# A change to a kernel

A Trainium2 kernel in Tile for eight cores. Each change is traced through the code before it is run; then its result is given, and at the end why.

## The inputs

From the reference program:

~~~python
kernel_name = 'mk_macaron_d2_jaxref_r8_be6ae6'
~~~

The reference program's inputs, by name, type and shape, before any split over the cores:

~~~text
L0_attn_x: bfloat16 [16, 512, 128]
L0_attn_WQ: bfloat16 [128, 128]
L0_attn_WK: bfloat16 [128, 128]
L0_attn_WV: bfloat16 [128, 128]
L0_ffn_Wg: bfloat16 [128, 8]
L0_ffn_bg: bfloat16 [8]
L0_ffn_W1: bfloat16 [8, 128, 512]
L0_ffn_b1: bfloat16 [8, 512]
L0_ffn_W2: bfloat16 [8, 512, 128]
L0_ffn_b2: bfloat16 [8, 128]
L1_attn_W_in: bfloat16 [512, 128]
L1_attn_conv_w1: bfloat16 [256, 4]
L1_attn_conv_b1: bfloat16 [256]
L1_attn_conv_w2: bfloat16 [256, 4]
L1_attn_conv_b2: bfloat16 [256]
L1_attn_conv_gates: bfloat16 [2]
L1_attn_W_x: bfloat16 [96, 256]
L1_attn_W_dt: bfloat16 [256, 64]
L1_attn_b_dt: bfloat16 [256]
L1_attn_A_log: bfloat16 [256, 16]
L1_attn_D_param: bfloat16 [256]
L1_attn_W_out: bfloat16 [128, 256]
L1_ffn_gate_w: bfloat16 [128, 8]
L1_ffn_w1: bfloat16 [8, 128, 512]
L1_ffn_b1: bfloat16 [8, 512]
L1_ffn_w2: bfloat16 [8, 512, 128]
L1_ffn_b2: bfloat16 [8, 128]
L1_ffn_gamma: bfloat16 [128]
L1_ffn_beta: bfloat16 [128]
~~~

## The kernel

This version passes the check below. Parts that the changes do not touch are left out, as marked.

~~~python
import concourse.bass as bass
import concourse.tile as tile
from concourse import mybir
from concourse.masks import make_identity
A = mybir.AluOpType
F = mybir.ActivationFunctionType
AX = mybir.AxisListType
BF = mybir.dt.bfloat16
FH = mybir.dt.float16
F32 = mybir.dt.float32
I32 = mybir.dt.int32
U32 = mybir.dt.uint32
CAP = 2458.0
EPS = 1e-5
NEG = -1.0e30
ALL = [list(range(8))]
def input_shard_spec():
    return {"L0_attn_x": (("core_a", "core_b", "hbm"), None, None)}
def kernel(tc, ins, outs):
    from contextlib import ExitStack
    nc = tc.nc
    V, S, G, PE, SP = nc.vector, nc.scalar, nc.gpsimd, nc.tensor, nc.sync
    out = outs[0]
    es = ExitStack()
    with es:
        cst = es.enter_context(tc.sbuf_pool(name="cst", bufs=1))
        wk = es.enter_context(tc.sbuf_pool(name="wk", bufs=2))
        w1p = es.enter_context(tc.sbuf_pool(name="w1p", bufs=1))
        htp = es.enter_context(tc.sbuf_pool(name="htp", bufs=6))
        f2p = es.enter_context(tc.sbuf_pool(name="f2p", bufs=5))
        hp = es.enter_context(tc.sbuf_pool(name="hp", bufs=3))
        hcp = es.enter_context(tc.sbuf_pool(name="hcp", bufs=2))
        dap = es.enter_context(tc.sbuf_pool(name="dap", bufs=8))
        ygp = es.enter_context(tc.sbuf_pool(name="ygp", bufs=2))
        mm = es.enter_context(tc.psum_pool(name="mm", bufs=2))
        yp = es.enter_context(tc.psum_pool(name="yp", bufs=2))
        ap_ = es.enter_context(tc.psum_pool(name="ac", bufs=2))
        mp = es.enter_context(tc.psum_pool(name="mp", bufs=2))
        dram = es.enter_context(tc.tile_pool(name="dr", bufs=1, space=bass.MemoryType.DRAM))
        pid = V.partition_id()
        xin = ins["L0_attn_x"]
        xb = [w1p.tile([128, 4, 128], BF, name=f"xk0{h}") for h in range(2)]
        for h in range(2):
            SP.dma_start(out=xb[h][:], in_=xin[h, :, :].rearrange("(p j) d -> p j d", j=4))
        def load(name, shape, ap, dt=BF):
            t = cst.tile(shape, dt, name=name)
            SP.dma_start(out=t[:], in_=ap)
            return t
# ... lines 49 to 54 left out
        def load_moe(i, pre, w1, b1, w2, b2):
            W1[i] = cst.tile([128, 8, 512], BF, name=f"W1_{i}")
            W2[i] = cst.tile([128, 8, 4, 128], BF, name=f"W2_{i}")
            b1b[i] = load(f"b1b{i}", [128, 8, 4], ins[b1][:, :].rearrange("e (p c) -> p e c", c=4))
            b2r[i] = cst.tile([32, 4, 128], BF, name=f"b2r{i}")
            G.memset(b2r[i][:], 0.0)
            for q in range(4):
                SP.dma_start(out=W1[i][:, 2 * q : 2 * q + 2, :], in_=ins[w1][2 * q : 2 * q + 2, :, :].rearrange("e d f -> d e f"))
                SP.dma_start(out=W2[i][:, 2 * q : 2 * q + 2, :, :], in_=ins[w2][2 * q : 2 * q + 2, :, :].rearrange("e (p c) d -> p e c d", c=4))
            for j in range(4):
                SP.dma_start(out=b2r[i][8 * j : 8 * j + 8, j, :], in_=ins[b2][:, :])
        load_moe(0, "L0", "L0_ffn_W1", "L0_ffn_b1", "L0_ffn_W2", "L0_ffn_b2")
        WQ = load("WQ", [128, 128], ins["L0_attn_WQ"][:, :])
        WK = load("WK", [128, 128], ins["L0_attn_WK"][:, :])
        WV = load("WV", [128, 128], ins["L0_attn_WV"][:, :])
# ... lines 70 to 83 left out
        idf = cst.tile([128, 128], F32, name="idf")
        make_identity(nc, idf[:])
        idb = cst.tile([128, 128], BF, name="idb")
        idh = cst.tile([128, 128], FH, name="idh")
        G.tensor_copy(out=idb[:], in_=idf[:])
        G.tensor_copy(out=idh[:], in_=idf[:])
        onesb = cst.tile([128, 128], BF, name="onesb")
        G.memset(onesb[:], 1.0)
        U = cst.tile([128, 128], BF, name="U")
        G.affine_select(out=U[:], in_=onesb[:], pattern=[[1, 128]], compare_op=A.is_gt, fill=0.0, base=0, channel_multiplier=-1)
        cmask = cst.tile([128, 128], BF, name="cmask")
        G.memset(cmask[:], 0.0)
        G.affine_select(out=cmask[:], in_=cmask[:], pattern=[[-1, 128]], compare_op=A.is_ge, fill=NEG, base=0, channel_multiplier=1)
        iota8 = cst.tile([128, 8], F32, name="iota8")
        G.iota(iota8[:], pattern=[[1, 8]], base=0, channel_multiplier=0, allow_small_or_imprecise_dtypes=True)
        rtab = cst.tile([128, 16], F32, name="rtab")
        G.memset(rtab[:, 0:8], 1.0)
        G.memset(rtab[:, 8:16], 0.0)
        rlt = cst.tile([128, 8], F32, name="rlt")
        V.tensor_copy(out=rlt[:], in_=rtab[:, bass.ds(8 - pid, 8)])
        def tof(src, shape, name):
            t = cst.tile(shape, F32, name=name)
            G.tensor_copy(out=t[:], in_=src[:])
            return t
# ... lines 108 to 112 left out
        x = [cst.tile([128, 4, 128], F32, name=f"x{h}") for h in range(2)]
        for h in range(2):
            G.tensor_copy(out=x[h][:], in_=xb[h][:])
        def rsqrt(v, n):
            y = wk.tile([128, n], F32, name="rs_y")
            t = wk.tile([128, n], F32, name="rs_t")
            V.tensor_scalar(out=y[:].bitcast(I32), in0=v[:].bitcast(I32), scalar1=1, scalar2=None, op0=A.arith_shift_right)
            V.tensor_scalar(out=y[:].bitcast(I32), in0=y[:].bitcast(I32), scalar1=-1.0, scalar2=float(0x5F3759DF), op0=A.mult, op1=A.add)
            for _ in range(2):
                V.scalar_tensor_tensor(out=t[:], in0=y[:], scalar=-0.5, in1=y[:], op0=A.mult, op1=A.mult)
                V.tensor_tensor(out=t[:], in0=t[:], in1=v[:], op=A.mult)
                V.scalar_tensor_tensor(out=y[:], in0=t[:], scalar=1.5, in1=y[:], op0=A.add, op1=A.mult)
            return y
        epsq = cst.tile([128, 2], F32, name="epsq")
        G.memset(epsq[:, 0:1], EPS)
        G.memset(epsq[:, 1:2], EPS * EPS)
        def ln(h, dt, double=False, act=False, src=None):
            src = x[h] if src is None else src
            st = wk.tile([128, 4, 6], F32, name="ln_st")
            mv = wk.tile([128, 4, 2], F32, name="ln_mv")
# ... lines 133 to 138 left out
            if act:
                r = wk.tile([128, n], F32, name="ln_ra")
                lv = wk.tile([128, n], F32, name="ln_lv")
# ... lines 142 to 145 left out
            else:
                ve = wk.tile([128, n], F32, name=f"ln_ve{n}")
# ... lines 148 to 152 left out
            xn = f2p.tile([128, 4, 128], F32, name="f2k") if dt == F32 else wk.tile([128, 4, 128], dt, name="xnh")
            for j in range(4):
                V.tensor_scalar(out=xn[:, j, :], in0=src[:, j, :], scalar1=mv[:, j, 0:1], scalar2=r[:, j : j + 1], op0=A.subtract, op1=A.mult)
            if double:
                ca = wk.tile([128, 4], F32, name="ln_ca")
                cbv = wk.tile([128, 4], F32, name="ln_cb")
# ... lines 159 to 165 left out
        def residual(h, res, eng):
            ca, cbv = res
            for j in range(4):
                eng.tensor_scalar(out=x[h][:, j, :], in0=x[h][:, j, :], scalar1=ca[:, j : j + 1], scalar2=cbv[:, j : j + 1], op0=A.mult, op1=A.add)
        def route(h, xf, i):
            ps = mp.tile([128, 4, 8], F32, name="mps")
            for j in range(4):
                PE.matmul(ps[:, j, :], lhsT=xf[:, j * 128 : (j + 1) * 128], rhs=Wg[i][:], start=True, stop=True)
            yield
            lg = wk.tile([128, 4, 8], F32, name="lg")
            if i == 0:
                V.tensor_tensor(out=lg[:], in0=ps[:], in1=bg0[:].unsqueeze(1).to_broadcast([128, 4, 8]), op=A.add)
            else:
                V.tensor_copy(out=lg[:], in_=ps[:])
            mx = wk.tile([128, 4, 8], F32, name="mx")
            mi = wk.tile([128, 4, 8], U32, name="mi")
            for j in range(4):
                V.max(out=mx[:, j, :], in_=lg[:, j, :])
                V.max_index(out=mi[:, j, :], in_max=mx[:, j, :], in_values=lg[:, j, :])
            yield
            idx = wk.tile([128, 4, 2], F32, name="idx")
            V.tensor_copy(out=idx[:], in_=mi[:, :, 0:2])
            oh = wk.tile([128, 4, 2, 8], BF, name=f"oh{h}")
            for k in range(2):
                V.tensor_tensor(out=oh[:, :, k, :], in0=iota8[:].unsqueeze(1).to_broadcast([128, 4, 8]), in1=idx[:, :, k : k + 1].to_broadcast([128, 4, 8]), op=A.is_equal)
            df = wk.tile([128, 4], F32, name=f"df{h}")
            V.tensor_tensor(out=df[:], in0=mx[:, :, 0], in1=mx[:, :, 1], op=A.subtract)
            yield
            return oh, df
        def halfgates(df):
            th = wk.tile([128, 4], F32, name="th")
            S.activation(th[:], df[:], F.Tanh, scale=0.5)
            g = wk.tile([128, 4, 2], F32, name="g")
            V.tensor_scalar(out=g[:, :, 0], in0=th[:], scalar1=0.25, scalar2=0.25, op0=A.mult, op1=A.add)
            V.tensor_scalar(out=g[:, :, 1], in0=th[:], scalar1=-0.25, scalar2=0.25, op0=A.mult, op1=A.add)
            return g
        def gates(oh, g, h):
            w = wk.tile([128, 4, 8], F32, name=f"w{h}")
            t = wk.tile([128, 4, 8], F32, name="wt")
            V.tensor_tensor(out=w[:], in0=oh[:, :, 0, :], in1=g[:, :, 0:1].to_broadcast([128, 4, 8]), op=A.mult)
            V.tensor_tensor(out=t[:], in0=oh[:, :, 1, :], in1=g[:, :, 1:2].to_broadcast([128, 4, 8]), op=A.mult)
            V.tensor_tensor(out=w[:], in0=w[:], in1=t[:], op=A.add)
            return w
        def gatesT(w, h):
            ps = mp.tile([32, 128], F32, name="mps")
            PE.transpose(ps[:], w[:].rearrange("p j e -> p (j e)"), idf[:])
            wT = wk.tile([32, 128], FH, name=f"wT{h}")
            V.tensor_copy(out=wT[:], in_=ps[:])
            return wT
        def capacity(ohs):
            cps = mp.tile([128, 16], F32, name="mps")
# ... lines 217 to 221 left out
            mine = wk.tile([128, 16], F32, name="cmine")
            V.tensor_copy(out=mine[:], in_=cps[:])
            every = wk.tile([128, 8, 16], F32, name="cevery")
            with tc.collective(replica_groups=ALL, shared_outs=[every[:]], sems=1) as cc:
                (recv,) = cc.sems
                inc = cc.remote_dma_broadcast_einops(every[:], mine[:], remote_sem=recv, repeat="R p f -> S p R f")
                cc.wait_inc(recv, 16, acquire=[every[:]])
            pos = []
            for h in range(2):
                pps = mp.tile([128, 4, 16], F32, name="mps")
                seq = []
                for jj in range(4):
                    seq.append((pps[:], U, ohs[h][:, jj, :, :].rearrange("p k e -> p (k e)").unsqueeze(1).to_broadcast([128, 4, 16])))
                if h == 1:
                    for jj in range(4):
                        seq.append((pps[:], onesb, ohs[0][:, jj, :, :].rearrange("p k e -> p (k e)").unsqueeze(1).to_broadcast([128, 4, 16])))
                for jj in range(3):
                    seq.append((pps[:, jj + 1 :, :], idb, ohs[h][:, jj, :, :].rearrange("p k e -> p (k e)").unsqueeze(1).to_broadcast([128, 3 - jj, 16])))
                for q, (o, l, r) in enumerate(seq):
                    PE.matmul(o, lhsT=l[:], rhs=r, start=(q == 0), stop=(q == len(seq) - 1), skip_group_check=True)
                ph = wk.tile([128, 4, 16], F32, name=f"pos{h}")
                V.tensor_copy(out=ph[:], in_=pps[:])
                pos.append(ph)
            em = wk.tile([128, 8, 16], F32, name="em")
            V.tensor_tensor(out=em[:], in0=every[:], in1=rlt[:].unsqueeze(2).to_broadcast([128, 8, 16]), op=A.mult)
            base = wk.tile([128, 16], F32, name="base")
            V.reduce_sum(out=base[:], in_=em[:].rearrange("p r k -> p k r"), axis=AX.X)
            tot = wk.tile([128, 8], F32, name="tot")
            V.reduce_sum(out=tot[:], in_=every[:, :, 0:8].rearrange("p r k -> p k r"), axis=AX.X)
            V.tensor_tensor(out=base[:, 8:16], in0=base[:, 8:16], in1=tot[:], op=A.add)
            thr = wk.tile([128, 16], F32, name="thr")
            V.tensor_scalar(out=thr[:], in0=base[:], scalar1=-1.0, scalar2=CAP, op0=A.mult, op1=A.add)
            res = []
            for h in range(2):
                kp = wk.tile([128, 4, 16], F32, name="kp")
                V.tensor_tensor(out=kp[:], in0=pos[h][:], in1=thr[:].unsqueeze(1).to_broadcast([128, 4, 16]), op=A.is_lt)
                o2 = wk.tile([128, 4, 2, 8], F32, name=f"ohk{h}")
                V.tensor_tensor(out=o2[:].rearrange("p j k e -> p j (k e)"), in0=kp[:], in1=ohs[h][:].rearrange("p j k e -> p j (k e)"), op=A.mult)
                res.append(o2)
            return res
        class Moe:
            def __init__(self, i, h, pool=True, wide=0, yact=False):
                self.yact = yact
                self.i, self.h, self.pool, self.wide = i, h, pool, wide
                self.out = None
                self.hT = {}
                self.acc = None
                self.pend, self.ypend = [], []
                self.w = None
                self.done1 = self.done2 = 0
            def prep(self, act=False, lnact=False, src=None):
                h, i = self.h, self.i
                self.xT = wk.tile([128, 512], FH, name=f"xT{h}")
                xn, res = yield from ln(h, F32, double=(i == 1), act=lnact, src=src)
                ps = mp.tile([128, 512], F32, name="mps")
                for j in range(4):
                    PE.transpose(ps[:, j * 128 : (j + 1) * 128], xn[:, j, :], idf[:])
                yield
                self.xf = xf = f2p.tile([128, 512], F32, name="f2k")
                if act:
                    if i == 1:
                        S.activation(self.xT[:], ps[:], F.Identity, scale=gaf[:, 0:1], bias=bef[:, 0:1])
                    else:
                        S.copy(self.xT[:], ps[:])
                if i == 1:
                    V.tensor_scalar(out=xf[:], in0=ps[:], scalar1=gaf[:, 0:1], scalar2=bef[:, 0:1], op0=A.mult, op1=A.add)
                else:
                    V.tensor_copy(out=xf[:], in_=ps[:])
                if not act:
                    V.tensor_copy(out=self.xT[:], in_=xf[:])
                if res is not None:
                    residual(h, res, V if not act else G)
                yield
            def route(self):
                self.oh, self.df = yield from route(self.h, self.xf, self.i)
            def th(self):
                self.g = halfgates(self.df)
            def gate(self, oh=None):
                self.w = gates(self.oh if oh is None else oh, self.g, self.h)
            def mm1(self, e, c0, c1):
                i = self.i
                if c0 == 0:
                    if self.wide == 2:
                        t = w1p.tile([128, 4, 512], FH, name=f"{'BC'[e // 4]}b{e % 4}")
                        self.hT[e] = [t[:, 0:2, :], t[:, 2:4, :]]
                    elif self.wide == 1 and e >= 6:
                        self.hT[e] = [dap.tile([128, 2, 512], FH, name="dA")[:] for _ in range(2)]
                    else:
                        t = htp.tile([128, 4, 512], FH, name="hT")
                        self.hT[e] = [t[:, 0:2, :], t[:, 2:4, :]]
                hT = self.hT[e]
                for c in range(c0, c1):
                    ps = mm.tile([128, 512], F32, name="mm1")
                    PE.matmul(ps[:], lhsT=W1[i][:, e, c::4], rhs=self.xT[:], start=True, stop=True)
                    S.activation(hT[c // 2][:, c % 2, :], ps[:], F.Gelu if i == 1 else F.Gelu_apprx_tanh, bias=b1[i][:, e, c : c + 1])
            def mm2(self, e, j0, j1):
                i, h = self.i, self.h
                hT = self.hT[e]
                if j0 == 0:
                    if self.w is None and len(self.ypend) >= 2:
                        self.y = ap_.tile([128, 4, 128], F32, name="acc")
                    else:
                        self.y = yp.tile([128, 4, 128], F32, name="y")
# ... lines 325 to 331 left out
            def gate_y(self):
                while self.ypend and self.w is not None:
                    e, y = self.ypend.pop(0)
                    yg = ygp.tile([128, 4, 128], FH, name="yg")
                    V.tensor_tensor(out=yg[:], in0=y[:], in1=self.w[:, :, e : e + 1].to_broadcast([128, 4, 128]), op=A.mult)
                    self.pend.append((e, yg))
                    if e == (5 if self.pool else 2):
                        self.wT = gatesT(self.w, self.h)
                    if self.ypend:
                        self.flush()
            def flush(self):
                while self.pend:
                    e, yg = self.pend.pop(0)
                    first = 6 if self.pool else 0
                    if e < first:
                        self.last = G.tensor_tensor(out=x[self.h][:], in0=x[self.h][:], in1=yg[:], op=A.add)
                        continue
                    if e == first:
                        self.acc = ap_.tile([128, 4, 128], F32, name="acc")
                    PE.matmul(self.acc[:], lhsT=idh[:], rhs=yg[:], start=(e == first), stop=(e == 7), skip_group_check=True)
                    if e == 6:
                        PE.matmul(self.acc[:], lhsT=self.wT[:], rhs=b2r[self.i][:], start=False, stop=False, skip_group_check=True)
            def finish(self):
                self.gate_y()
                self.flush()
                if self.out is None:
                    V.tensor_tensor(out=x[self.h][:], in0=x[self.h][:], in1=self.acc[:], op=A.add)
                else:
                    for u in range(2):
                        V.tensor_tensor(out=self.out[u][:].rearrange("p (j d) -> p j d", j=2), in0=x[self.h][:, 2 * u : 2 * u + 2, :], in1=self.acc[:, 2 * u : 2 * u + 2, :], op=A.add)
        fifo = []
        cur = [None]
        def half1(m):
            e, k = m.done1 // 2, m.done1 % 2
            m.mm1(e, 2 * k, 2 * k + 2)
            m.done1 += 1
            fifo.append((m, e, k))
        def pick(m, pri, early):
            cand = fifo if cur[0] is None else [t for t in fifo if t[0] is cur[0]]
            if cur[0] is None and pri is not None:
                cand = [t for t in fifo if t[0] is pri] + [t for t in fifo if t[0] is not pri]
            seen = set()
            for t in cand:
# ... lines 375 to 377 left out
                seen.add(id(q))
                if (q.w is None and not early) or (q.w is None and k == 0 and len(q.ypend) >= (4 if q.pool else 3)) or q.done1 < 2 * e + 2 or (q is m and q.done1 == 2 * e + 2):
                    if pri is None:
                        return None
                    continue
                fifo.remove(t)
                cur[0] = q if k == 0 else None
                return t
            return None
        def tick(m=None, side=None, n=1, fast=False, lagj=0, pri=None, early=False):
            first, second = [], []
            if m is not None and m.done1 < 16:
                e, k = m.done1 // 2, m.done1 % 2
                first = [(e, 2 * k), (e, 2 * k + 1)]
                m.done1 += 1
            for _ in range(2 if (len(fifo) > (3 if fast else 4) or m is None) else 1):
                t = pick(m, pri, early)
                if t is None:
                    break
                second += [(t[0], t[1], 2 * t[2]), (t[0], t[1], 2 * t[2] + 1)]
            if first:
                fifo.append((m, first[0][0], first[0][1] // 2))
            per = (len(second) + 1) // 2 if first else len(second)
            for u in range(2):
                if first:
                    m.mm1(first[u][0], first[u][1], first[u][1] + 1)
                for q, e, j in second[u * per : (u + 1) * per]:
                    q.mm2(e, j, j + 1)
                    if j == lagj:
                        q.gate_y()
                    if j == max(lagj + 1, 3 if m is not None else 1):
                        q.flush()
                    if j == 3 and e == 7:
                        q.finish()
            if side is not None:
                for _ in range(n):
                    next(side, None)
        def drain(m, side=None, n=1):
            while any(q is m for q, _, _ in fifo):
                tick(None, side, n)
        C, vaug, pT = {}, [], []
        def setup_attn():
            mps_ = mp.tile([128, 128], F32, name="mps")
            PE.matmul(mps_[:], lhsT=WQ[:], rhs=WK[:], start=True, stop=True)
            Mqk = C['Mqk'] = cst.tile([128, 128], FH, name="Mqk")
            V.tensor_copy(out=Mqk[:], in_=mps_[:])
            wtp = mp.tile([128, 128], BF, name="mps")
            PE.transpose(wtp[:], WV[:], idb[:])
            WVT = C['WVT'] = cst.tile([128, 128], BF, name="WVT")
            V.tensor_copy(out=WVT[:], in_=wtp[:])
            vaug[:] = [cst.tile([128, 4, 130], FH, name="vaug")] * 2
            pT[:] = [cst.tile([128, 4, 512], FH, name="pT")] * 2
            G.memset(vaug[0][:], 1.0)
            G.memset(pT[0][:], 0.0)
        def xT_nat(h, name, act=False):
            xn, _ = yield from ln(h, FH)
            ps = mp.tile([128, 512], FH, name="mps")
# ... lines 435 to 437 left out
            xT = wk.tile([128, 512], FH, name=name)
            o, i = xT[:].rearrange("d (p j) -> d j p", j=4), ps[:].rearrange("d (j p) -> d j p", j=4)
            if act:
                S.copy(o, i)
            else:
                V.tensor_copy(out=o, in_=i)
            return xT
        def attn_a(h, st):
            xT = yield from xT_nat(h, "xTn")
            qps = mp.tile([128, 512], F32, name="mps")
            PE.matmul(qps[:], lhsT=C["Mqk"][:], rhs=xT[:], start=True, stop=True)
            qT = hp.tile([128, 512], FH, name="hs")
            V.tensor_scalar(out=qT[:], in0=qps[:], scalar1=float(128.0**-0.5), scalar2=None, op0=A.mult)
            yield
            nm = wk.tile([128, 4], F32, name="snm")
            m4 = wk.tile([128, 4], F32, name="sm")
            st["ss"], st["nm"] = [], nm
            for i in range(4):
                n = (i + 1) * 128
                sp_ = mp.tile([128, 512], F32, name="mps")
                PE.matmul(sp_[:, 0:n], lhsT=qT[:, i * 128 : n], rhs=xT[:, 0:n], start=True, stop=False, skip_group_check=True)
                PE.matmul(sp_[:, i * 128 : n], lhsT=idb[:], rhs=cmask[:], start=False, stop=True, skip_group_check=True)
                z = hp.tile([128, 512], BF, name="db")
                V.tensor_scalar(out=z[:, 0:n], in0=sp_[:, 0:n], scalar1=0.0, scalar2=NEG, op0=A.is_equal, op1=A.mult)
                s = f2p.tile([128, 512], F32, name="f2k")
                V.tensor_tensor_reduce(out=s[:, 0:n], in0=sp_[:, 0:n], in1=z[:, 0:n], scale=1.0, scalar=-3.0e38, op0=A.add, op1=A.max, accum_out=m4[:, i : i + 1])
                G.tensor_scalar(out=nm[:, i : i + 1], in0=m4[:, i : i + 1], scalar1=-1.0, scalar2=None, op0=A.mult)
                st["ss"].append(s)
                yield
            vps = mp.tile([128, 4, 128], F32, name="mps")
# ... lines 468 to 471 left out
        def attn_b(h, st):
            ps = []
            for i in range(4):
                n = (i + 1) * 128
                p = dap.tile([128, 512], FH, name="dA")
                S.activation(p[:, 0:n], st["ss"][i][:, 0:n], F.Exp, bias=st["nm"][:, i : i + 1])
                ps.append(p)
            yield
            for i in range(4):
                n = (i + 1) * 128
                p = ps[i]
                tp = mp.tile([128, 4, 128], FH, name="mps")
# ... lines 484 to 487 left out
            for jj in range(2):
                ops = mp.tile([128, 2, 130], F32, name="mps")
# ... lines 490 to 493 left out
                ri = wk.tile([128, 2], F32, name="ri")
# ... lines 495 to 499 left out
        def setup_mamba():
# ... lines 501 to 505 left out
            dg = cst.tile([128, 2, 2, 4, 128], BF, name="dg")
            for k in range(2):
                for c in range(2):
                    for j in range(4):
                        G.tensor_scalar(out=dg[:, k, c, j, :], in0=idb[:], scalar1=cwf[k][:, c, j : j + 1], scalar2=None, op0=A.mult)
            dD = cst.tile([128, 2, 128], BF, name="dD")
            for c in range(2):
                G.tensor_scalar(out=dD[:, c, :], in0=idb[:], scalar1=Dpf[:, c : c + 1], scalar2=None, op0=A.mult)
            r["dg"], r["dD"] = dg, dD
            WinT = cst.tile([128, 4, 128], BF, name="WinT")
            tp = mp.tile([128, 4, 128], BF, name="mps")
            for c in range(4):
                PE.transpose(tp[:, c, :], Win[:, c, :], idb[:])
            V.tensor_copy(out=WinT[:], in_=tp[:])
            WxT = cst.tile([128, 2, 96], BF, name="WxT")
            tp = mp.tile([128, 2, 96], BF, name="mps")
            for c in range(2):
                PE.transpose(tp[:, c, :], Wx[:, c * 128 : (c + 1) * 128], idb[0:96, 0:96])
            V.tensor_copy(out=WxT[:], in_=tp[:])
            WdtT = cst.tile([64, 2, 128], BF, name="WdtT")
            tp = mp.tile([64, 2, 128], BF, name="mps")
            for c in range(2):
                PE.transpose(tp[:, c, :], Wdt[:, c, :], idb[:])
            V.tensor_copy(out=WdtT[:], in_=tp[:])
            WoT = cst.tile([128, 2, 128], BF, name="WoT")
            tp = mp.tile([128, 2, 128], BF, name="mps")
            for c in range(2):
                PE.transpose(tp[:, c, :], Wout[:, c * 128 : (c + 1) * 128], idb[:])
            V.tensor_copy(out=WoT[:], in_=tp[:])
            r.update(WinT=WinT, WxT=WxT, WdtT=WdtT, WoT=WoT)
            An = cst.tile([128, 2, 16], F32, name="An")
# ... lines 537 to 539 left out
            gm = cst.tile([128, 2], F32, name="gm")
            gmx = cst.tile([128, 1], F32, name="gmx")
# ... lines 542 to 544 left out
            gs = cst.tile([128, 1], F32, name="gs")
# ... lines 546 to 549 left out
            Wxg = cst.tile([128, 2, 2, 96], FH, name="Wxg")
# ... lines 551 to 553 left out
            r["xpad"] = [[cst.tile([128, 518], FH, name=f"xpad{h}{c}") for c in range(2)] for h in range(2)]
# ... lines 555 to 558 left out
        bcd = [dram.tile([32, 512], FH, name=f"bcd{h}") for h in range(2)]
        def evac(act, o, i):
            if act:
                S.copy(o, i)
            else:
                V.tensor_copy(out=o, in_=i)
        def mamba_1(h, r, m, act=False):
            m["xT"] = yield from xT_nat(h, "xTn", act)
            yield
            for c in range(2):
                ps = mp.tile([128, 512], F32, name="mps")
                PE.matmul(ps[:], lhsT=r["WinT"][:, c, :], rhs=m["xT"][:], start=True, stop=True)
                evac(act or c == 0, r["xpad"][h][c][:, 6:518], ps[:])
            yield
        def mamba_2(h, r, m):
            m["xc"], m["zs"], m["xk"] = [], [], []
            for c in range(2):
                xk = []
                for k in range(2):
                    ps = mp.tile([128, 512], F32, name="mps")
                    for j in range(4):
                        o = 6 - (3 - j) * (k + 1)
                        PE.matmul(ps[:], lhsT=r["dg"][:, k, c, j, :], rhs=r["xpad"][h][c][:, o : o + 512], start=(j == 0), stop=(j == 3))
                    t = w1p.tile([128, 512], FH, name=f"xk{k}{c}")
                    S.activation(t[:], ps[:], F.Silu, bias=r["cbf"][k][:, c : c + 1])
                    xk.append(t)
                m["xk"].append(xk)
            ps = mp.tile([96, 512], F32, name="mps")
            for q in range(4):
                PE.matmul(ps[:], lhsT=r["Wxg"][:, q % 2, q // 2, :], rhs=m["xk"][q // 2][q % 2][:], start=(q == 0), stop=(q == 3))
            bc = w1p.tile([96, 512], FH, name="bc")
            S.copy(bc[64:96, :], ps[64:96, :])
            SP.dma_start(out=bcd[h][:], in_=bc[64:96, :])
            V.tensor_copy(out=bc[0:64, :], in_=ps[0:64, :])
            m["dtl"] = bc[0:64, :]
            for c in range(2):
                ps = mp.tile([128, 512], F32, name="mps")
                PE.matmul(ps[:], lhsT=r["WinT"][:, 2 + c, :], rhs=m["xT"][:], start=True, stop=True)
                z = wk.tile([128, 512], FH, name=f"zs{c}")
                S.activation(z[:], ps[:], F.Silu)
                m["zs"].append(z)
            m["Bb"] = [w1p.tile([128, 4, 512], FH, name=f"Bb{q}") for q in range(4)]
            m["Cb"] = [w1p.tile([128, 4, 512], FH, name=f"Cb{q}") for q in range(4)]
            for q in range(4):
                SP.dma_start(out=m["Bb"][q][:], in_=bcd[h][4 * q : 4 * q + 4, :].partition_broadcast(128))
                SP.dma_start(out=m["Cb"][q][:], in_=bcd[h][16 + 4 * q : 20 + 4 * q, :].partition_broadcast(128))
        def mamba_3(h, r, m):
            for c in range(2):
                xk = m["xk"][c]
                xcc = wk.tile([128, 512], FH, name=f"xc{c}")
                V.tensor_scalar(out=xcc[:], in0=xk[0][:], scalar1=r["gm"][:, 0:1], scalar2=None, op0=A.mult)
                V.scalar_tensor_tensor(out=xcc[:], in0=xk[1][:], scalar=r["gm"][:, 1:2], in1=xcc[:], op0=A.mult, op1=A.add)
                m["xc"].append(xcc)
                yield
        def mamba_4(h, r, m, quick=False):
            m["dls"], m["dxs"], m["yz"] = [], [], []
            for c in range(2):
                ps = mp.tile([128, 512], F32, name="mps")
                PE.matmul(ps[:], lhsT=r["WdtT"][:, c, :], rhs=m["dtl"], start=True, stop=True)
                dl = wk.tile([128, 512], F32, name=f"dl{c}")
                S.activation(dl[:], ps[:], F.Softplus, bias=r["bdtf"][:, c : c + 1])
                dx = wk.tile([128, 512], BF, name=f"dx{c}")
                (V if quick and c == 0 else G).tensor_tensor(out=dx[:], in0=dl[:], in1=m["xc"][c][:], op=A.mult)
                m["dls"].append(dl)
                m["dxs"].append(dx)
        def scan_a(r, m, q):
            c, n = q // 8, (q % 8) * 2
            dA = dap.tile([128, 2, 512], BF, name="dA")
            for q2 in range(2):
                S.activation(dA[:, q2, :], m["dls"][c][:], F.Exp, scale=r["An"][:, c, n + q2 : n + q2 + 1])
            m.setdefault("dA", {})[q] = dA
        late = []
        def scan_late():
            while late:
                late.pop(0)()
        def scan_b(r, m, q, direct=False):
            c, n = q // 8, (q % 8) * 2
            if n == 0:
                m[f"yps{c}"] = ap_.tile([128, 512], F32, name="acc")
                PE.matmul(m[f"yps{c}"][:], lhsT=r["dD"][:, c, :], rhs=m["xc"][c][:], start=True, stop=False)
            yps = m[f"yps{c}"]
            dA = m["dA"].pop(q)
            db = hp.tile([128, 2, 512], BF, name="db")
            if direct:
                for q2 in range(2):
                    ps = mm.tile([128, 512], F32, name="mm1")
                    for c2 in range(2):
                        PE.matmul(ps[:], lhsT=r["WxT"][:, c2, 64 + n + q2 : 65 + n + q2].to_broadcast([128, 128]), rhs=m["xc"][c2][:], start=(c2 == 0), stop=(c2 == 1))
                    V.tensor_tensor(out=db[:, q2, :], in0=ps[:], in1=m["dxs"][c][:], op=A.mult)
            else:
                G.tensor_tensor(out=db[:], in0=m["dxs"][c][:].unsqueeze(1).to_broadcast([128, 2, 512]), in1=m["Bb"][n // 4][:, n % 4 : n % 4 + 2, :], op=A.mult)
            hs = hp.tile([128, 2, 512], BF, name="hs")
            for q2 in range(2):
                V.tensor_tensor_scan(out=hs[:, q2, :], data0=dA[:, q2, :], data1=db[:, q2, :], initial=0.0, op0=A.mult, op1=A.add)
                if q2 == 0:
                    scan_late()
            def cmul():
                hc = hcp.tile([128, 2, 512], BF, name="hc")
                (G if q % 3 == 1 else V).tensor_tensor(out=hc[:], in0=hs[:], in1=m["Cb"][n // 4][:, n % 4 : n % 4 + 2, :], op=A.mult)
                for q2 in range(2):
                    PE.matmul(yps[:], lhsT=idb[:], rhs=hc[:, q2, :], start=False, stop=(n + q2 == 15))
            late.append(cmul)
        def scan_end(m, c):
            t = w1p.tile([128, 512], BF, name=f"yz{c}")
            V.tensor_tensor(out=t[:], in0=m[f"yps{c}"][:], in1=m["zs"][c][:], op=A.mult)
            m["yz"].append(t)
        def mamba_b(h, r, m):
            ops = mp.tile([128, 4, 128], F32, name="mps")
            for j in range(4):
                for c in range(2):
                    PE.matmul(ops[:, j, :], lhsT=m["yz"][c][:, j::4], rhs=r["WoT"][:, c, :], start=(c == 0), stop=(c == 1))
            V.tensor_tensor(out=x[h][:], in0=ops[:], in1=x[h][:], op=A.add)
        def send(m, last):
            h = m.h
            for u in range(2):
                if last:
                    every = w1p.tile([128, 8, 256], BF, name=f"Bb{u}")
                else:
                    every = htp.tile([128, 8, 256], BF, name="hT")
                with tc.collective(replica_groups=ALL, shared_outs=[every[:]], sems=1) as cc:
                    (recv,) = cc.sems
                    cc.remote_dma_broadcast_einops(every[:], m.out[u][:], remote_sem=recv, repeat="R p f -> S p R f")
                    cc.wait_inc(recv, 16, acquire=[every[:]])
                SP.dma_start(
                    out=out[:, :, :].rearrange("(r b) (p j) d -> b p r j d", b=2, j=4)[h, :, :, 2 * u : 2 * u + 2, :].rearrange("p r j d -> p r (j d)"),
                    in_=every[:],
                )
        def run(*gens):
            gens = list(gens)
            while gens:
                for g in list(gens):
                    if next(g, gens) is gens:
                        gens.remove(g)
        def chain(*gens):
            for g in gens:
                yield from g
        def attention(h, st):
            yield from attn_a(h, st)
        warm = cst.tile([128, 1], F32, name="warm")
        V.memset(warm[:], 0.0)
        ACT, PEE, DVE = mybir.EngineType.Activation, mybir.EngineType.PE, mybir.EngineType.DVE
        A0, A1 = Moe(0, 0), Moe(0, 1)
        B0, B1 = Moe(0, 0, wide=2), Moe(0, 1, wide=1)
        C0, C1 = Moe(1, 0, pool=False, wide=2), Moe(1, 1, pool=False)
        D0, D1 = Moe(1, 0, pool=False), Moe(1, 1)
        for m in (D0, D1):
            m.out = [wk.tile([128, 256], BF, name=f"omine{u}") for u in range(2)]
        with tc.manual_schedule(engines={ACT}):
            with tc.manual_schedule(engines={PEE}):
                S.activation(warm[:], warm[:], F.Gelu_apprx_tanh)
                run(A0.prep(act=True, src=xb[0]), A1.prep(act=True, src=xb[1]))
                p = chain(A0.route(), A1.route())
                for _ in range(3):
                    tick(A0, p, 3)
                run(p)
                A0.th()
                A1.th()
                ohk = capacity([A0.oh, A1.oh])
                for _ in range(2):
                    tick(A0, early=True)
                for _ in range(2):
                    tick(A0, early=True, fast=True)
                A0.gate(ohk[0])
                A1.gate(ohk[1])
                A0.gate_y()
                A0.flush()
                while A0.done1 < 16:
                    tick(A0, fast=True)
                while any(q is A0 for q, _, _ in fifo):
                    tick(None)
                    tick(A1, fast=True)
            if True:
                setup_attn()
                st = {}
                p = attn_a(0, st)
                for _ in range(9):
                    tick(A1, p, 1)
                run(p)
                p = chain(attn_b(0, st), B0.prep(act=True))
                next(p)
                while A1.done1 < 16:
                    tick(A1, p, 2, fast=True)
                run(p)
                drain(A1)
                st1 = {}
                p = chain(attn_a(1, st1), B0.route())
                for _ in range(11):
                    tick(B0, p, 1)
                run(p)
                with tc.issue_after(A1.last.ins if hasattr(A1.last, 'ins') else A1.last):
                    r = setup_mamba()
                p = attn_b(1, st1)
                next(p)
                while B0.done1 < 16:
                    tick(B0, p, 2)
                run(p)
            with tc.manual_schedule(engines={PEE}):
                run(chain(B1.prep(act=True), B1.route()))
                half1(B1)
                B0.th()
                B1.th()
                ohk = capacity([B0.oh, B1.oh])
                for _ in range(2):
                    half1(B1)
                    tick(None, early=True, pri=B0)
                    tick(None, early=True, pri=B0)
                half1(B1)
                B0.gate(ohk[0])
                B1.gate(ohk[1])
                B0.gate_y()
                B0.flush()
                n = 0
                while any(q is B0 for q, _, _ in fifo):
                    tick(B1 if n % 2 == 0 else None, pri=B0)
                    n += 1
                p = chain(C0.prep(act=True), C0.route())
                next(p)
                for _ in range(4):
                    tick(B1, p, 1)
                for _ in range(2):
                    tick(C0, p, 1, fast=True, pri=C0)
                run(p)
                C0.th()
                C0.gate()
                while C0.done1 < 16:
                    tick(C0, fast=True, pri=C0)
                while any(q is C0 for q, _, _ in fifo):
                    tick(None, pri=C0)
                m0, m1 = {}, {}
                p = mamba_1(0, r, m0)
                while B1.done1 < 16:
                    tick(B1, p, 1, fast=True)
                run(p)
                while any(q is B1 for q, _, _ in fifo):
                    tick(None)
                mamba_2(0, r, m0)
            if True:
                q = chain(C1.prep(act=True), C1.route())
                run(mamba_3(0, r, m0))
                mamba_4(0, r, m0, True)
                ne = [0]
                def exps(upto):
                    while ne[0] <= min(upto, 31):
                        scan_a(r, (m0, m1)[ne[0] // 16], ne[0] % 16)
                        ne[0] += 1
                def step(g, **kw):
                    scan_b(r, (m0, m1)[g // 16], g % 16, **kw)
            with tc.manual_schedule(engines={DVE}):
                exps(0)
                step(0, direct=True)
                next(q), next(q), next(q)
                exps(1)
                step(1, direct=True)
                next(q), next(q)
                exps(3)
                tick(C1)
                step(2)
                run(q)
                C1.th()
                for _ in range(3):
                    tick(C1)
                step(3)
                C1.gate()
                for _ in range(4):
                    tick(C1, lagj=2)
                exps(9)
                for g in range(4, 8):
                    step(g)
                    tick(C1, lagj=2)
                    tick(C1, lagj=2)
                g = 8
                while any(q is C1 for q, _, _ in fifo):
                    tick(None, lagj=2)
                    tick(None, lagj=2)
                    step(g)
                    if g == 8:
                        scan_end(m0, 0)
                    g += 1
                exps(g + 3)
                p = mamba_1(1, r, m1, True)
                next(p), next(p), next(p)
                step(g)
                g += 1
                run(p)
                mamba_2(1, r, m1)
                step(g)
                g += 1
                run(mamba_3(1, r, m1))
                mamba_4(1, r, m1)
                print("g", g)
                while g < 16:
                    exps(g + 7)
                    step(g)
                    g += 1
                exps(g + 7)
                step(16)
                scan_end(m0, 1)
                exps(24)
                step(17)
                mamba_b(0, r, m0)
                exps(25)
                p = chain(D0.prep(act=True), D0.route())
                next(p), next(p), next(p), next(p)
                step(18)
                next(p), next(p)
                exps(26)
                step(19)
                next(p)
                tick(D0)
                tick(D0)
                step(20)
                run(p)
                tick(D0)
                D0.th()
                tick(D0)
                tick(D0)
                step(21)
                D0.gate()
                for g in range(22, 26):
                    tick(D0, lagj=2)
                    tick(D0, lagj=2)
                    tick(D0, lagj=2) if D0.done1 < 16 else None
                    step(g)
                    if g == 24:
                        scan_end(m1, 0)
                while D0.done1 < 16:
                    tick(D0, lagj=2)
                exps(31)
                g = 26
                while any(q is D0 for q, _, _ in fifo):
                    if g < 31:
                        step(g)
                        g += 1
                    tick(None, lagj=2)
                while g < 32:
                    step(g)
                    g += 1
                send(D0, False)
                scan_late()
                scan_end(m1, 1)
                mamba_b(1, r, m1)
                run(D1.prep(act=True))
                p = D1.route()
                for _ in range(4):
                    tick(D1, p, 1)
                run(p)
                D1.th()
                D1.gate()
                while D1.done1 < 16:
                    tick(D1, fast=True)
                drain(D1)
                send(D1, True)
~~~

## The check

Each version is built for the chip and then run in the instruction-level simulator with its race detector on. The run must end, and the outputs must be finite and agree with the reference within bounds. A version can fail by a data race, a semaphore race, a deadlock, NaN or inf, wrong values, a read of memory that it has not written, or a refusal by the build. The simulator fills memory that was never written with NaN and refuses most reads of bytes that still belong to an earlier tile. Tile gives a tile its slot at its first write; tiles of one tag take their slots in the order in which the code first writes them, while other ready work may be reordered; a deadlock over slots is found when the kernel is built.

## Change 1, to the kernel above

~~~diff
--- before.py
+++ after.py
@@ -29,7 +29,7 @@
         htp = es.enter_context(tc.sbuf_pool(name="htp", bufs=6))
         f2p = es.enter_context(tc.sbuf_pool(name="f2p", bufs=5))
         hp = es.enter_context(tc.sbuf_pool(name="hp", bufs=3))
-        hcp = es.enter_context(tc.sbuf_pool(name="hcp", bufs=2))
+        hcp = es.enter_context(tc.sbuf_pool(name="hcp", bufs=4))
         dap = es.enter_context(tc.sbuf_pool(name="dap", bufs=8))
         ygp = es.enter_context(tc.sbuf_pool(name="ygp", bufs=2))
         mm = es.enter_context(tc.psum_pool(name="mm", bufs=2))
@@ -615,7 +615,7 @@
             for c in range(2):
                 ps = mp.tile([128, 512], F32, name="mps")
                 PE.matmul(ps[:], lhsT=r["WdtT"][:, c, :], rhs=m["dtl"], start=True, stop=True)
-                dl = wk.tile([128, 512], F32, name=f"dl{c}")
+                dl = w1p.tile([128, 512], F32, name=f"dl{c}")
                 S.activation(dl[:], ps[:], F.Softplus, bias=r["bdtf"][:, c : c + 1])
                 dx = wk.tile([128, 512], BF, name=f"dx{c}")
                 (V if quick and c == 0 else G).tensor_tensor(out=dx[:], in0=dl[:], in1=m["xc"][c][:], op=A.mult)
@@ -627,10 +627,13 @@
             for q2 in range(2):
                 S.activation(dA[:, q2, :], m["dls"][c][:], F.Exp, scale=r["An"][:, c, n + q2 : n + q2 + 1])
             m.setdefault("dA", {})[q] = dA
-        late = []
+        late, accq = [], []
         def scan_late():
             while late:
                 late.pop(0)()
+        def acc_flush(keep=0):
+            while len(accq) > keep:
+                accq.pop(0)()
         def scan_b(r, m, q, direct=False):
             c, n = q // 8, (q % 8) * 2
             if n == 0:
@@ -655,10 +658,14 @@
             def cmul():
                 hc = hcp.tile([128, 2, 512], BF, name="hc")
                 (G if q % 3 == 1 else V).tensor_tensor(out=hc[:], in0=hs[:], in1=m["Cb"][n // 4][:, n % 4 : n % 4 + 2, :], op=A.mult)
-                for q2 in range(2):
-                    PE.matmul(yps[:], lhsT=idb[:], rhs=hc[:, q2, :], start=False, stop=(n + q2 == 15))
+                def acc():
+                    for q2 in range(2):
+                        PE.matmul(yps[:], lhsT=idb[:], rhs=hc[:, q2, :], start=False, stop=(n + q2 == 15))
+                accq.append(acc)
             late.append(cmul)
-        def scan_end(m, c):
+            acc_flush(2)
+        def scan_end(m, c, keep=0):
+            acc_flush(keep)
             t = w1p.tile([128, 512], BF, name=f"yz{c}")
             V.tensor_tensor(out=t[:], in0=m[f"yps{c}"][:], in1=m["zs"][c][:], op=A.mult)
             m["yz"].append(t)
@@ -786,14 +793,16 @@
                     tick(None, pri=C0)
                 m0, m1 = {}, {}
                 p = mamba_1(0, r, m0)
+                next(p), next(p), next(p)
                 while B1.done1 < 16:
-                    tick(B1, p, 1, fast=True)
-                run(p)
+                    tick(B1, fast=True)
                 while any(q is B1 for q, _, _ in fifo):
                     tick(None)
+                run(p)
+                q = chain(C1.prep(act=True), C1.route())
+                next(q), next(q), next(q)
                 mamba_2(0, r, m0)
-            if True:
-                q = chain(C1.prep(act=True), C1.route())
+                next(q), next(q)
                 run(mamba_3(0, r, m0))
                 mamba_4(0, r, m0, True)
                 ne = [0]
@@ -803,108 +812,105 @@
                         ne[0] += 1
                 def step(g, **kw):
                     scan_b(r, (m0, m1)[g // 16], g % 16, **kw)
-            with tc.manual_schedule(engines={DVE}):
-                exps(0)
-                step(0, direct=True)
-                next(q), next(q), next(q)
-                exps(1)
-                step(1, direct=True)
-                next(q), next(q)
-                exps(3)
-                tick(C1)
-                step(2)
-                run(q)
-                C1.th()
-                for _ in range(3):
+                with tc.manual_schedule(engines={DVE}):
+                    exps(0)
+                    step(0, direct=True)
+                    exps(2)
+                    run(q)
+                    C1.th()
                     tick(C1)
-                step(3)
-                C1.gate()
-                for _ in range(4):
-                    tick(C1, lagj=2)
-                exps(9)
-                for g in range(4, 8):
-                    step(g)
-                    tick(C1, lagj=2)
-                    tick(C1, lagj=2)
-                g = 8
-                while any(q is C1 for q, _, _ in fifo):
-                    tick(None, lagj=2)
-                    tick(None, lagj=2)
-                    step(g)
-                    if g == 8:
-                        scan_end(m0, 0)
-                    g += 1
-                exps(g + 3)
-                p = mamba_1(1, r, m1, True)
-                next(p), next(p), next(p)
-                step(g)
-                g += 1
-                run(p)
-                mamba_2(1, r, m1)
-                step(g)
-                g += 1
-                run(mamba_3(1, r, m1))
-                mamba_4(1, r, m1)
-                print("g", g)
-                while g < 16:
-                    exps(g + 7)
+                    step(1)
+                    tick(C1)
+                    tick(C1)
+                    step(2)
+                    C1.gate()
+                    for _ in range(4):
+                        tick(C1, lagj=2)
+                    exps(7)
+                    step(3)
+                    for g in range(4, 8):
+                        for _ in range(3):
+                            if C1.done1 < 16:
+                                tick(C1, lagj=2)
+                        step(g)
+                    exps(12)
+                    g = 8
+                    while any(q is C1 for q, _, _ in fifo):
+                        tick(None, lagj=2)
+                        tick(None, lagj=2)
+                        step(g)
+                        g += 1
+                    print("g", g)
+                    p = mamba_1(1, r, m1, True)
+                    next(p), next(p), next(p)
                     step(g)
                     g += 1
-                exps(g + 7)
-                step(16)
-                scan_end(m0, 1)
-                exps(24)
-                step(17)
-                mamba_b(0, r, m0)
-                exps(25)
-                p = chain(D0.prep(act=True), D0.route())
-                next(p), next(p), next(p), next(p)
-                step(18)
-                next(p), next(p)
-                exps(26)
-                step(19)
-                next(p)
-                tick(D0)
-                tick(D0)
-                step(20)
-                run(p)
-                tick(D0)
-                D0.th()
-                tick(D0)
-                tick(D0)
-                step(21)
-                D0.gate()
-                for g in range(22, 26):
-                    tick(D0, lagj=2)
-                    tick(D0, lagj=2)
-                    tick(D0, lagj=2) if D0.done1 < 16 else None
+                    scan_end(m0, 0, 1)
+                    run(p)
+                    mamba_2(1, r, m1)
                     step(g)
-                    if g == 24:
-                        scan_end(m1, 0)
-                while D0.done1 < 16:
-                    tick(D0, lagj=2)
-                exps(31)
-                g = 26
-                while any(q is D0 for q, _, _ in fifo):
-                    if g < 31:
+                    g += 1
+                    exps(15)
+                    run(mamba_3(1, r, m1))
+                    mamba_4(1, r, m1)
+                    while g < 16:
+                        exps(g + 7)
                         step(g)
                         g += 1
-                    tick(None, lagj=2)
-                while g < 32:
-                    step(g)
-                    g += 1
-                send(D0, False)
-                scan_late()
-                scan_end(m1, 1)
-                mamba_b(1, r, m1)
-                run(D1.prep(act=True))
-                p = D1.route()
-                for _ in range(4):
-                    tick(D1, p, 1)
-                run(p)
-                D1.th()
-                D1.gate()
-                while D1.done1 < 16:
-                    tick(D1, fast=True)
-                drain(D1)
-                send(D1, True)
+                    exps(g + 7)
+                    step(16)
+                    step(17)
+                    scan_end(m0, 1, 1)
+                    exps(25)
+                    step(18)
+                    mamba_b(0, r, m0)
+                    p = chain(D0.prep(act=True), D0.route())
+                    next(p), next(p), next(p)
+                    step(19)
+                    next(p), next(p)
+                    exps(26)
+                    tick(D0)
+                    run(p)
+                    tick(D0)
+                    step(20)
+                    tick(D0)
+                    D0.th()
+                    tick(D0)
+                    tick(D0)
+                    step(21)
+                    D0.gate()
+                    for g in range(22, 27):
+                        for _ in range(3):
+                            if D0.done1 < 16:
+                                tick(D0, lagj=2)
+                        step(g)
+                        if g == 25:
+                            scan_end(m1, 0, 1)
+                    while D0.done1 < 16:
+                        tick(D0, lagj=2)
+                    exps(31)
+                    g = 27
+                    while any(q is D0 for q, _, _ in fifo):
+                        if g < 31:
+                            step(g)
+                            g += 1
+                        tick(None, lagj=2)
+                        tick(None, lagj=2)
+                    while g < 32:
+                        step(g)
+                        g += 1
+                    send(D0, False)
+                    scan_late()
+                    scan_end(m1, 1)
+                    mamba_b(1, r, m1)
+                    run(D1.prep(act=True))
+                    p = D1.route()
+                    for _ in range(4):
+                        tick(D1, p, 1)
+                    run(p)
+                    D1.th()
+                    D1.gate()
+                    while D1.done1 < 16:
+                        tick(D1, fast=True)
+                    drain(D1)
+                    send(D1, True)
~~~

### Trace

**Step 1, the hunks in order.**
- `hcp` goes from 2 to 4 buffers (tag `hc`, 128 x 2 x 512 BF16, 2048 bytes per partition each).
- `dl{c}` moves from `wk` (2 buffers) to `w1p` (1 buffer).
- A new list `accq` and `acc_flush(keep)`.
- `cmul` no longer issues the two matmuls into `yps`. It queues `acc`, and `scan_b` ends with `acc_flush(2)`.
- `scan_end` takes `keep` and flushes first.
- `mamba_1(0)` is started before the B1 ticks, and C1's prep is started before `mamba_2(0)`.
- `if True:` disappears. The scan section is indented into the preceding `with tc.manual_schedule(engines={PEE})`, with `{DVE}` nested inside it.
- The ticks, steps and `exps` are rearranged. Tags involved: `acc` (PSUM, 2), `dA` (8), `mps`, `hT`, `Bb`/`Cb`.

**Step 2, `hc` and space.** Can an unread `hc` lose its slot? In step g, `scan_late` runs cmul g-1. At that point `accq` holds at most 3 entries, and `acc_flush(2)` cuts it to 2. At most three unread tiles face 4 slots. In bytes, `hcp` adds 2 x 2048 = 4096 and `dl` gives back 2 x 2048 = 4096, so the sum is unchanged.

**Step 3, `dl` with one buffer.** m1's Softplus in `mamba_4(1, r, m1)` overwrites m0's `dl`. The last readers are m0's exps and the `dx` multiplies. `exps(15)` stands before `mamba_3(1)` and `mamba_4(1)`, so all sixteen m0 exps are emitted earlier on ScalarE, which is under `{ACT}`. This closes.

**Step 4, g by hand.** C1 gets 3 ticks before `C1.gate()`, with no picks because `w` is None and `early` is False. Four more make 7. Three per g at 4, 5 and 6 bring `done1` to 16. Each tick after the gate picks one entry, so three remain in `fifo`. Two `tick(None, lagj=2)` pick 2 and then 1, and C1 finishes before `step(8)`. The loop leaves g = 9. Lines 375 to 377 of `pick` are left out; the printed conditions give this count.

**Step 5, `dA`.** With 8 slots, does any `exps` run past them? After step 7, `exps(12)` leaves 8..12, which is 5. At g = 11, `exps(15)` leaves 11..15, which is 5. `exps(18)` leaves 11..18, which is 8. At g = 16, `exps(23)` leaves 8. After step 17, `exps(25)` leaves 18..25, which is 8. `exps(26)` after step 19 leaves 7, and `exps(31)` after step 26 leaves 5. The count never exceeds 8.

**Step 6, is each accumulation complete when read?** After step 9, `accq` is [7, 8]; `scan_end(m0, 0, 1)` flushes 7, the last for `yps0`. After step 17 it is [15, 16], and 15 goes. After step 25 it is [23, 24], and 23 goes. The final call uses `keep=0` after `scan_late()`. The sums are complete where they are read.

**Step 7, the `acc` slots, first half.** Two slots. `yps0` of m0 opens at step 0, and C1's accumulator opens during the ticks. Step 8 opens `yps1` of m0; C1 has finished by then (step 4), so its slot can be freed by earlier work. Step 16 opens m1's `yps0` while only m0's `yps1` is live. No third tile so far.

**Step 8, D0's accumulator.** Five D0 ticks precede `D0.gate()`, leaving `fifo` with 5 entries. At g = 22, tick 6 sees 5 > 4 and picks (0,0) and (0,1). Tick 7 picks (1,0). Tick 8 picks (1,1), whose j = 2 calls `gate_y` and whose j = 3 calls `flush`. Lines 325 to 331 of `mm2` are left out, so the exact tick at which `ypend` receives y is not visible. Either way expert 0 is flushed by about here, two steps ahead of step 24. `flush` has `if e == first: self.acc = ap_.tile(...)` with `first = 0`, since D0 has `pool=False`. D0's accumulator is released only by `finish`, after e = 7. Ticks 9 to 11 come before step 23 and ticks 12 to 14 before step 24, so D0 has not finished at step 24.

**Step 9, step 24.** Here q = 8, c = 1, n = 0, so `scan_b` begins with `m["yps1"] = ap_.tile(... name="acc")` and `PE.matmul(m["yps1"][:], ... start=True ...)`. The two slots are held as follows.
- m1's `yps0` still needs acc 21 and 22, which `acc_flush(2)` left in `accq` at the end of step 23, and acc 23, whose `cmul` has not run. It then needs the VectorE read in `scan_end(m1, 0, 1)`, placed after step 25.
- D0's accumulator still needs the identity matmuls of the later experts and `finish`.

All those matmuls are emitted after the `yps1` matmul.

**Step 10, can TensorE go around it?** The earlier version also had three live tiles here: it called `scan_end(m1, 0)` only after `step(24)`. But its scan section lay outside the `{PEE}` block, so the scheduler could place the remaining `yps0` matmuls ahead of the blocked `yps1` matmul. The new indentation puts the section under `{PEE}`, which fixes TensorE in code order. The `yps1` matmul must therefore be issued before acc 21 to 23, while its slot is freed only after them. D0's slot is no way out either, because its remaining matmuls follow on the same engine. This is a closed cycle over slots.

**Step 11, other places.** `mamba_2(1)` at g = 10 refills `Bb`/`Cb` (one buffer each) while steps 11 to 15 still read m0's copies. Those DMAs are on SP, and nothing needed by steps 11 to 15 is queued behind them, so they simply wait. m0's `yz0` is read by `mamba_b(0)` before m1's is written. `C1.prep` is created after B1 has left `fifo`, so it reads a finished `x[1]`. How far `next(q)` gets depends partly on left-out lines of `ln`.

**Step 12, weighing.** The cycle of steps 8 to 10 follows from code order on TensorE with two `acc` slots and should be met when slots are assigned, before any value is computed. The remaining doubt is whether the nested manual schedules really hold TensorE in order. The forecast is a deadlock over `acc` at step 24.

Verdict before the run: it deadlocks (chance of passing: 12 in 100).

### Result

The version deadlocked.

~~~text
concourse.bass_interp.DeadlockException: Deadlock detected!
Tile acc_3637 (needed by I-3638, InstMatmult from kernel.py::641) is waiting for a slot of tag 'acc' (without tag= or offset=, a tile's tag is its name) of pool 'ac' (bufs=2); all of that tag's slots are held by acc_3270, acc_3514.
Tile db_3780 (needed by I-3781, InstTensorTensor from kernel.py::652) is waiting for a slot of tag 'db' (without tag= or offset=, a tile's tag is its name) of pool 'hp' (bufs=3); all of that tag's slots are held by db_3694, db_3716, db_3771.
If the tiles on a line above must be live at the same time, raise bufs= for their tag or give some of them another tag.
Core 0, ins I-3646, InstMatmult from kernel.py::663 deadlocked waiting for instruction I-3638, InstMatmult from kernel.py::641 to start in instruction I-3646
Core 0, ins I-3647, InstMatmult from kernel.py::663 deadlocked waiting for instruction I-3646, InstMatmult from kernel.py::663 to start in instruction I-3647
Core 0, ins I-3650, InstMatmult from kernel.py::315 deadlocked waiting for instruction I-3647, InstMatmult from kernel.py::663 to start in instruction I-3650
Core 0, ins I-3651, InstActivation from kernel.py::316 deadlocked waiting for instruction I-3650, InstMatmult from kernel.py::315 to complete in instruction I-3651
Core 0, ins I-3653, InstMatmult from kernel.py::328 deadlocked waiting for instruction I-3650, InstMatmult from kernel.py::315 to start in instruction I-3653
Core 0, ins I-3654, InstMatmult from kernel.py::328 deadlocked waiting for instruction I-3653, InstMatmult from kernel.py::328 to start in instruction I-3654
Core 0, ins I-3655, InstMatmult from kernel.py::328 deadlocked waiting for instruction I-3654, InstMatmult from kernel.py::328 to start in instruction I-3655
Core 0, ins I-3658, InstMatmult from kernel.py::315 deadlocked waiting for instruction I-3656, InstMatmult from kernel.py::328 to start in instruction I-3658
[cut]
~~~

## Trying a fix

Steps 9 and 10 found it: acc_3637, for I-3638 at line 641, is m1's yps1; acc_3270 and acc_3514 are yps0 and D0's accumulator. I-3646 and I-3647 at 663 are queued yps0 matmuls behind I-3638. Repair: close yps0 before step(24).

~~~diff
--- before.py
+++ after.py
@@ -884,7 +884,8 @@
                             if D0.done1 < 16:
                                 tick(D0, lagj=2)
+                        if g == 24:
+                            scan_late()
+                            scan_end(m1, 0)
                         step(g)
-                        if g == 25:
-                            scan_end(m1, 0, 1)
                     while D0.done1 < 16:
                         tick(D0, lagj=2)
~~~

scan_late() queues acc 23, and scan_end(m1, 0) issues acc 21 to 23 and reads yps0, so step(24) waits only on earlier code. D0's accumulator and yps1 then fill both slots. Unread hc tiles only get fewer, and yz0 of m0 was read after step 18. Steps 8 and 16 have a free slot. The db wait looks like a consequence. The main risk is a fault hidden after step 24. Chance of passing: 80 in 100.

The patched version passed the check.

The run confirms that closing `yps0` before `step(24)` ends the deadlock and that nothing after step 24 fails the check; the patched version was not run on a chip. It cures the fault and keeps the change's `{PEE}` block and queue. It gives up the delay of acc 21 to 23 at this one place, since acc 21 would have been issued only at the end of step 24: VectorE reads `yps0` before step 24's scans instead of after step 25. The printed code shows no other place to mend.

## Why change 1 failed

The deciding rule comes from code and message: a slot is freed only after the last use of its tile, so where live tiles hold every slot of the tag, at least one of them must be freed without any instruction that stands behind the waiting instruction on an engine kept in code order. The earlier kernel also opened `yps1` before m1's `yps0` was closed, but its scan section lay outside `{PEE}`, so the scheduler could place the remaining `yps0` matmuls first.

On a chip. The build stops while the instructions are being ordered, so no program exists and nothing reaches a chip.

The trace in hindsight. The forecast of a deadlock over `acc` at step 24 was right, and steps 8 to 10 decided it. Step 10's claim that TensorE is held in code order was an assumption about the nested schedules; the message's waits of one matmul for another "to start" settle that doubt.

Step 8 rested partly on left-out lines of `mm2` and `pick`, and step 4 on those of `pick`.

Step 11 names too few readers in "steps 11 to 15 still read m0's copies": `mamba_2(1, r, m1)` is called before step 10, so steps 10 to 15 read them, and step 9's `cmul` as well. The patched version passed with that order unchanged.

To carry over. When matmuls are delayed in a queue and TensorE is put under a manual schedule, list the live PSUM tiles at each new first matmul. Where they hold every slot of the tag, check that at least one of them can be freed without any instruction that stands behind that matmul on TensorE.
